# A change to a kernel

A Trainium2 kernel in raw Bass. Each change is traced through the code before it is run; then its result is given, and at the end why.

## The inputs

From the reference program:

~~~python
kernel_name = 'mk_xattn_ffn_d4_seqx_r8_e91ff7'
~~~

The reference program's inputs, by name, type and shape:

~~~text
x: float32 [128, 64, 128]
ctx_1024: float32 [128, 64, 128]
mask_Bx1xSxS2_if1: int32 [128, 1, 64, 64]
mask_Bx1x1xS2_bk0: bool [128, 1, 1, 64]
mask_Bx1xSxS2_ik1: int32 [128, 1, 64, 64]
mask_BxSxS2_ik1: int32 [128, 64, 64]
L0_xattn_W_q: float32 [128, 128]
L0_xattn_b_q: float32 [128]
L0_xattn_W_k: float32 [128, 128]
L0_xattn_b_k: float32 [128]
L0_xattn_W_v: float32 [128, 128]
L0_xattn_b_v: float32 [128]
L0_xattn_W_o: float32 [128, 128]
L0_xattn_b_o: float32 [128]
L0_ffn_gate_w: float32 [128, 8]
L0_ffn_gate_b: float32 [8]
L0_ffn_expert_w: float32 [8, 128, 128]
L0_ffn_expert_b: float32 [8, 128]
L1_xattn_Wq: float32 [128, 128]
L1_xattn_Wk: float32 [128, 128]
L1_xattn_Wv: float32 [128, 128]
L1_xattn_Wo: float32 [128, 128]
L1_xattn_rel_bias: float32 [16, 32]
L1_ffn_gate_w: float32 [2, 128]
L1_ffn_w1: float32 [2, 128, 512]
L1_ffn_b1: float32 [2, 512]
L1_ffn_w2: float32 [2, 512, 128]
L1_ffn_b2: float32 [2, 128]
L1_ffn_sw1: float32 [128, 512]
L1_ffn_sb1: float32 [512]
L1_ffn_sw2: float32 [512, 128]
L1_ffn_sb2: float32 [128]
L2_xattn_Wq: float32 [128, 128]
L2_xattn_bq: float32 [128]
L2_xattn_Wk: float32 [128, 128]
L2_xattn_bk: float32 [128]
L2_xattn_Wv: float32 [128, 128]
L2_xattn_bv: float32 [128]
L2_xattn_Wo: float32 [128, 128]
L2_xattn_bo: float32 [128]
L2_ffn_router_w: float32 [7, 128]
L2_ffn_routing_bias: float32 [7]
L2_ffn_sw1: float32 [352, 128]
L2_ffn_sw2: float32 [128, 352]
L2_ffn_sw3: float32 [352, 128]
L2_ffn_ew1: float32 [7, 352, 128]
L2_ffn_ew2: float32 [7, 128, 352]
L2_ffn_ew3: float32 [7, 352, 128]
L3_xattn_gamma: float32 [128]
L3_xattn_beta: float32 [128]
L3_ffn_Wq: float32 [4, 128, 128]
L3_ffn_bq: float32 [4, 128]
L3_ffn_Wk: float32 [4, 128, 128]
L3_ffn_bk: float32 [4, 128]
L3_ffn_Wv: float32 [4, 128, 128]
L3_ffn_bv: float32 [4, 128]
L3_ffn_Wg1: float32 [128, 128]
L3_ffn_bg1: float32 [128]
L3_ffn_Wg2: float32 [128, 4]
L3_ffn_bg2: float32 [4]
L3_ffn_Wo: float32 [128, 128]
L3_ffn_bo: float32 [128]
~~~

## The kernel

This version passes the check below. Parts that the changes do not touch are left out, as marked.

~~~python
from contextlib import ExitStack
import itertools
import math
import numpy as np
import concourse.bass as bass
from concourse import mybir
ALU = mybir.AluOpType
ACT = mybir.ActivationFunctionType
AX = mybir.AxisListType
F32 = mybir.dt.float32
F32R = mybir.dt.float32r
BF16 = mybir.dt.bfloat16
# ... lines 13 to 15 left out
S = 64
B2 = 2
H = 16
# ... lines 19 to 24 left out
def wait(eng, sem, n, last=None):
    if isinstance(n, int):
        if last is not None:
            n = min(n, last)
        if n <= 0:
            return
    eng.wait_ge(sem, n)
# ... lines 32 to 44 left out
def allocate(c, nc, ctx, NT):
# ... lines 46 to 53 left out
    c.ident_bf = c.sb("ident_bf", [P, P], BF16)
    c.head_of_row = c.sb("head_of_row", [P, 4])
    c.batch_of_row = c.sb("batch_of_row", [P, P], BF16)
def load_x(c, x_dram, parts, sems, rel=None, first=None):
# ... lines 58 to 61 left out
    with ExitStack() as ctx:
# ... lines 63 to 65 left out
        if rel:
            table = ctx.enter_context(c.nc.sbuf_tensor("rel_table", [H, 32], F32))
            line = ctx.enter_context(c.nc.sbuf_tensor("rel_line", [H, 2 * S], F32))
            flip = ctx.enter_context(c.nc.sbuf_tensor("rel_flip_f32", [P, P], F32))
# ... lines 70 to 81 left out
        def _(act):
            if rel:
                act.dma_start(table[:, :], rel["dram"]).then_inc(loaded, 16)
# ... lines 85 to 91 left out
        def _(pool):
# ... lines 93 to 96 left out
            run(pool.tensor_copy(c.ident_bf[:, :], c.ident[:, :]))
            run(pool.memset(c.head_of_row[:, :], 1.0))
            run(pool.memset(c.batch_of_row[:, :], 1.0))
# ... lines 100 to 105 left out
            for g in range(4):
                part = c.batch_of_row[32 * g:32 * g + 32, :]
# ... lines 108 to 111 left out
            if rel:
                run = chain(pool, flipped)
                run(pool.memset(flip[:, :], 0.0))
                for total in (S - 1, S - 1 + S, S - 1 + P):
                    run(pool.affine_select(out=flip[:, :], in_=flip[:, :], compare_op=ALU.not_equal, fill=1.0,
                                           base=-total, pattern=[[1, P]], channel_multiplier=1))
                run(pool.tensor_copy(rel["flip"][:, :], flip[:, :]))
                pool.wait_ge(lined, len(runs))
                pool.dma_start(rel["scratch"], line[:, :]).then_inc(written, 16)
# ... lines 121 to 124 left out
        def _(dve):
            if rel:
# ... lines 127 to 137 left out
def spread_relative(sp, rel, spread):
    for b in range(B2):
        sp.dma_start(rel["bias"][S * b:S * b + S, :, :],
                     bass.AP(rel["scratch"].tensor, 0, [[1, S], [2 * S, H], [1, S]])).then_inc(spread, 16)
def split_relative(pool, rel, spread, made):
    bias, high, parts = rel["bias"], rel["high"], rel["parts"]
# ... lines 144 to 149 left out
class Scales:
    def __init__(self, c, name, sems, den=None, times=None, tiles=None):
        self.tiles = slice(0, tiles or c.NT)
# ... lines 153 to 209 left out
def attention(c, name, sems, w, mask=None, key_mask=False, rel=None, scale=1.0, ctxT=None, q_bias=None, k_bias=None,
# ... lines 211 to 214 left out
    masked = mask is not None
    with ExitStack() as ctx:
        sb = lambda n, shape, dt=F32: ctx.enter_context(nc.sbuf_tensor(f"{name}_{n}", shape, dt))
        pb = lambda n, shape: ctx.enter_context(nc.psum_tensor(f"{name}_{n}", shape, F32))
# ... lines 219 to 232 left out
        PT = sb("probs_T", [P, 2, 8, P])
# ... lines 234 to 236 left out
        if masked:
# ... lines 238 to 240 left out
        psS = pb("S", [P, 4, 512])
# ... lines 242 to 247 left out
        mask_loaded = [sem(f"mask_loaded{r}") for r in range(RING)] if masked else []
        xhat_made, xT_done, xT_kept = sem("xhat_made"), sem("xT_done"), sem("xT_kept")
        qk_done, qk_kept, v_done, v_kept = sem("qk_done"), sem("qk_kept"), sem("v_done"), sem("v_kept")
        wide_made, mask_made, s_done = sem("wide_made"), sem("mask_made"), sem("s_done")
        max_made, less_made = sem("max_made"), sem("less_made")
# ... lines 253 to 264 left out
        if ready:
            others, CH = slice(ready, NT), 8
# ... lines 267 to 280 left out
        def _(sp):
            def step(i, r):
# ... lines 283 to 291 left out
                for u, s in at(i, r, 0):
# ... lines 293 to 295 left out
                    if masked:
                        wait(sp, mask_made, u - 3)
# ... lines 298 to 308 left out
                run_steps(sp, NT, DEPTH, RING, step)
                if ready:
                    sp.wait_ge(c.written, 16)
                for dst, src in late:
                    sp.dma_start(dst, src).then_inc(late_landed, 16)
                if late:
                    sp.wait_ge(late_landed, 16 * len(late))
                if split:
                    sp.wait_ge(split_stored, 16 * EXPERTS)
            else:
                for u in range(0, NT, GT):
                    sp.wait_ge(x_summed, u + GT)
                    sp.dma_start(out[u * P:(u + GT) * P, :].rearrange("(t p) d -> p t d", p=P), c.x[:, u:u + GT, :]
                                 ).then_inc(stored, 16)
                sp.wait_ge(stored, 16 * (NT // GT))
        @block.gpsimd
        def _(pool):
            if key_mask:
                pool.memset(M_raw[:, :, :, :], 1).then_inc(mask_filled, 1)
            pool.memset(Vb[:, :, :, :, :, :], 0.0).then_inc(zeroed, 1)
            pool.wait_ge(zeroed, 1)
            pool.memset(Vb[0:S, :, :, :, 0, DH:DH + 1], 1.0).then_inc(zeroed, 1)
            pool.memset(Vb[S:P, :, :, :, 1, DH:DH + 1], 1.0).then_inc(zeroed, 1)
            pool.wait_ge(zeroed, 3)
            def step(i, r):
                if masked:
                    for u, s in at(i, r, 2):
                        wait(pool, mask_loaded[s], turns(u, s, 64))
                        wait(pool, s_done, u - 3)
                if moe:
                    for u, s in at(i, r, 1):
                        wait(pool, xhat_made, u + 1)
                for u, s in at(i, r, 3):
                    wait(pool, qk_kept, u + 1)
                    wait(pool, s_done, u - 3)
                    pool.tensor_tensor(
                        wide[:, s],
                        flat[:, s, :].rearrange("p (b n) -> p b n", b=B2).unsqueeze(2).broadcast_to([P, B2, 4, S]),
                        c.head_of_row[:, :].unsqueeze(1).unsqueeze(3).broadcast_to([P, B2, 4, S]),
                        ALU.mult).then_inc(wide_made, 1)
                if not moe:
                    for u, s in at(i, r, 0):
                        wait(pool, xT_done, u - 3)
                        scales.ready(pool, u)
                        pool.tensor_scalar(xhat[:, s, :], c.x[:, u, :], c.rstd[:, bass.ds(u, 1)],
                                           c.nmr[:, bass.ds(u, 1)], ALU.mult, ALU.add).then_inc(xhat_made, 1)
                if ready and i == ready - 1:
                    wait(pool, rest_made, 1)
                if masked:
                    for u, s in at(i, r, 2):
                        pool.tensor_scalar(Mb[:, s], M_raw[:, s], 0.0, MASKED, ALU.is_equal, ALU.mult
                                           ).then_inc(mask_made, 1)
                if out_bias is not None:
                    for u, s in at(i, r, 1):
                        pool.tensor_tensor(c.x[:, u, :], c.x[:, u, :], out_bias, ALU.add).then_inc(x_based, 1)
                if split and i % 8 in (4, 5, 6) and i // 8 < EXPERTS:
                    e, q = i // 8, i % 8 - 4
                    piece = slice(q * PIECE, (q + 1) * PIECE)
                    if q == 0:
                        pool.wait_ge(raw_loaded, 16 * (e + 1))
                        wait(pool, split_stored, 16 * e)
                    pool.tensor_copy(halves[:, 0, piece], raw[:, piece]).then_inc(hi_made, 1)
                    pool.wait_ge(hi_made, 3 * e + q + 1)
                    pool.tensor_tensor(halves[:, 1, piece], raw[:, piece], halves[:, 0, piece], ALU.subtract
                                       ).then_inc(lo_made, 1)
            run_steps(pool, NT, DEPTH, RING, step)
            if gates:
                gate_constants(pool, gates, sem("gate_constants"), 4)
        @block.tensor
        def _(pe):
            def transposed(u, s, half):
                for gj in range(4):
                    h = 8 * half + 2 * gj
                    mm = pe.transpose(psPT[:, P * gj:P * gj + P],
                                      less[:, s % 2, h:h + 2, :].rearrange("p h k -> p (h k)"), c.ident[:, :])
                return mm
            def step(i, r):
                if isinstance(i, int) and 2 <= i < 6:
                    for _ in range(12):
                        pe.matmul(psO[:, 0:P], c.ident_bf[:, :], c.ident_bf[:, :], start=True, stop=True)
# ... lines 389 to 397 stand in the diff
                    else:
                        for b in range(B2):
                            for h in range(2):
                                mm = pe.matmul(psQKV[S * h:S * h + S, 256 + S * b:256 + S * b + S].rearrange(
                                    "p (g d) -> p g d", d=DH), xT[:, s, b * S:b * S + S],
                                               Wc[:, s, b, 2 * P:3 * P].rearrange(
                                                   "k (g h d) -> k g h d", g=8, h=2)[:, :, h, :],
# ... lines 405 to 412 stand in the diff
                                      rel["parts"][:, 4 * g:4 * g + 4, :].rearrange("p h k -> p (h k)"),
                                      start=True, stop=True, skip_group_check=True)
                    if masked:
                        for g in range(4):
                            rows = slice(32 * g, 32 * g + 32)
                            if key_mask:
                                pe.matmul(psS[:, g, 0:256], c.batch_of_row[rows, :],
                                          Mb[rows, s, 0, :].unsqueeze(1).broadcast_to([32, 4, S]),
                                          start=rel is None, stop=True, skip_group_check=True)
                                continue
                            for q in range(4):
                                pe.matmul(psS[32 * q:32 * q + 32, g, 0:256], c.ident_bf[rows, rows],
                                          Mb[rows, s, q, :].unsqueeze(1).broadcast_to([32, 4, S]),
                                          start=True, stop=True, skip_group_check=True,
                                          tile_position=(32 * g, 32 * q))
                    wait(pe, wide_made, u + 1)
                    for g in range(4):
                        for b in range(B2):
                            mm = pe.matmul(psS[S * b:S * b + S, g, 0:256],
                                           still[32 * g:32 * g + 32, s, S * b:S * b + S],
                                           wide[32 * g:32 * g + 32, s, b].rearrange("p j n -> p (j n)"),
                                           start=not masked, stop=True, skip_group_check=True)
                    mm.then_inc(s_done, 1)
                for u, s in at(i, r, 1):
                    wait(pe, xhat_made, u + 1)
                    wait(pe, xT_kept, u)
                    wait(pe, x_summed, u - 6)
                    pe.transpose(psTY[:, 0:P], xhat[:, s, :], c.ident[:, :]).then_inc(xT_done, 1)
                for u, s in at(i, r, 7):
                    wait(pe, on_made, u + 1)
                    pe.transpose(psO[:, ON:ON + P], On[:, s, :], c.ident[:, :]).then_inc(oT_done, 1)
                for u, s in at(i, r, 5):
                    wait(pe, less_made, u + 1)
                    wait(pe, pt1_kept, u)
                    transposed(u, s, 0).then_inc(pt0_done, 1)
                for u, s in at(i, r, 2):
                    wait(pe, xT_kept, u + 1)
                    wait(pe, qk_kept, u)
                    wait(pe, v_kept, u - 1)
                    if not moe:
                        wait(pe, ctx_loaded[s], turns(u, s, 16))
                    if moe:
                        wait(pe, wc_made, u + 1)
                        for o in (0, P):
                            for b in range(B2):
                                mm = pe.matmul(psQKV[:, o + S * b:o + S * b + S], Wc[:, s, b, o:o + P],
                                               xT[:, s, S * b:S * b + S], start=o == 0 and b == 0, stop=True,
                                               skip_group_check=True)
                    else:
                        pe.matmul(psQKV[:, 0:P], w["q"][:, 0, :], xT[:, s, :], start=True, stop=True,
                                  skip_group_check=True)
                        mm = pe.matmul(psQKV[:, P:2 * P], w["k"][:, 0, :], ctx_sb[:, s, :], start=False, stop=True,
                                       skip_group_check=True)
                    mm.then_inc(qk_done, 1)
                for u, s in at(i, r, 6):
                    wait(pe, oT_kept, u)
                    wait(pe, v_kept, u + 1)
                    wait(pe, pt1_kept, u + 1)
                    for gj in range(8):
                        for q in (0, 2, 1, 3):
                            rows = slice(32 * q, 32 * q + 32)
                            mm = pe.matmul(psO[rows, 18 * gj:18 * gj + 18], PT[:, s % 2, gj, rows],
                                           Vb[:, s, q // 2, gj].rearrange("p h d -> p (h d)"),
                                           start=gj == 0, stop=True, skip_group_check=True,
                                           tile_position=(0, 32 * q))
                    mm.then_inc(o_done, 1)
                for u, s in at(i, r, 7):
                    wait(pe, oT_kept, u + 1)
                    wait(pe, xT_kept, u + 7, NT)
                    wait(pe, x_summed, u)
                    pe.matmul(psTY[:, Y:Y + P], oT[:, s, :], w["o"][:, :], start=True, stop=True,
                              skip_group_check=True).then_inc(y_done, 1)
                for u, s in at(i, r, 5):
                    wait(pe, pt0_kept, u + 1)
                    transposed(u, s, 1).then_inc(pt1_done, 1)
            run_steps(pe, NT, DEPTH, RING, step)
        @block.scalar
        def _(act):
            if scales:
                scales.scalar(act)
            def step(i, r):
                if moe:
                    for u, s in at(i, r, 0):
                        _, first_at = nc.values_load_multi_w_load_instructions(
                            moe["at"][0:1, 0, bass.ds(B2 * u, B2)], engines=(mybir.EngineType.Activation,),
                            min_val=0, max_val=3 * 3 * P, skip_runtime_bounds_check_because=IN_RANGE)
                for u, s in at(i, r, 4):
                    if isinstance(u, int) and u == 0:
                        act.wait_ge(zeroed, 3)
                    wait(act, v_done, u + 1)
                    wait(act, o_done, u - 3)
                    for h in range(2):
                        if not moe:
                            for b in range(B2):
                                last = act.activation(
                                    Vb[S * h:S * h + S, s, b, :, h, 0:DH],
                                    psQKV[S * b:S * b + S, 256:384].rearrange(
                                        "p (g h d) -> p h g d", g=8, h=2)[:, h], ACT.Copy)
                            continue
                        last = act.activation(
                            Vb[S * h:S * h + S, s, :, :, h, 0:DH],
                            psQKV[S * h:S * h + S, 256:384].rearrange("p (b g d) -> p b g d", b=B2, g=8), ACT.Copy)
                    last.then_inc(v_kept, 1)
                if moe:
                    for u, s in at(i, r, 0):
                        wait(act, wc_made, u - 3)
                        act.activation(Wa[:, s, 0, :], w_all[:, bass.ds(first_at[0], 3 * P)], ACT.Copy,
                                       scale=moe["two"][:, 0, bass.ds(B2 * u, 1)])
                for u, s in at(i, r, 7):
                    wait(act, oT_done, u + 1)
                    wait(act, y_done, u - 3)
                    if moe:
                        for b in range(B2):
                            last = act.activation(oT[:, s, S * b:S * b + S], psO[:, ON + S * b:ON + S * b + S],
                                                  ACT.Identity, bias=moe["v_bias"][:, bass.ds(B2 * u + b, 1)])
                        last.then_inc(oT_kept, 1)
                    elif v_bias_col is not None:
                        act.activation(oT[:, s, :], psO[:, ON:ON + P], ACT.Identity, bias=v_bias_col
                                       ).then_inc(oT_kept, 1)
                    else:
                        act.activation(oT[:, s, :], psO[:, ON:ON + P], ACT.Copy).then_inc(oT_kept, 1)
                if not moe:
                    for u, s in at(i, r, 1):
                        wait(act, xT_done, u + 1)
                        wait(act, qk_done, u - 3)
                        act.activation(xT[:, s, :], psTY[:, 0:P], ACT.Copy).then_inc(xT_kept, 1)
                for u, s in at(i, r, 5):
                    wait(act, o_done, u - 1)
                    wait(act, pt0_done, u + 1)
                    act.activation(PT[:, s % 2, 0:4, :].rearrange("p g n -> p (g n)"), psPT[:, :], ACT.Exp
                                   ).then_inc(pt0_kept, 1)
                for u, s in at(i, r, 2):
                    wait(act, qk_done, u + 1)
                    wait(act, s_done, u - 3)
                    wait(act, wide_made, u - 3)
                    qd, kd = still, flat
                    if moe:
                        for b in range(B2):
                            cols = slice(S * b, S * b + S)
                            act.activation(qd[:, s, cols], psQKV[:, cols], ACT.Identity, scale=scale,
                                           bias=moe["q_bias"][:, bass.ds(B2 * u + b, 1)])
                            last = act.activation(kd[:, s, cols], psQKV[:, P + S * b:P + S * b + S], ACT.Identity,
                                                  bias=moe["k_bias"][:, bass.ds(B2 * u + b, 1)])
                        last.then_inc(qk_kept, 1)
                    elif q_bias is not None:
                        scales.ready(act, u, True)
                        act.activation(qd[:, s, :], psQKV[:, 0:P], ACT.Identity, scale=scale, bias=q_bias)
                        act.activation(kd[:, s, :], psQKV[:, P:2 * P], ACT.Identity, bias=k_bias).then_inc(qk_kept, 1)
                    else:
                        act.activation(qd[:, s, :], psQKV[:, 0:P], ACT.Copy)
                        act.activation(kd[:, s, :], psQKV[:, P:2 * P], ACT.Copy).then_inc(qk_kept, 1)
                if moe:
                    for u, s in at(i, r, 0):
                        act.activation(Wa[:, s, 1, :], w_all[:, bass.ds(first_at[1], 3 * P)], ACT.Copy,
                                       scale=moe["two"][:, 0, bass.ds(B2 * u + 1, 1)]).then_inc(wa_made, 1)
                for u, s in at(i, r, 5):
                    wait(act, pt1_done, u + 1)
                    act.activation(PT[:, s % 2, 4:8, :].rearrange("p g n -> p (g n)"), psPT[:, :], ACT.Exp
                                   ).then_inc(pt1_kept, 1)
                for u, s in at(i, r, 0) if moe else ():
                    wait(act, xT_done, u - 3)
                    act.activation(xhat[:, s, :], c.x[:, u, :], ACT.Identity, bias=c.nmr[:, bass.ds(u, 1)],
                                   scale=c.rstd[:, bass.ds(u, 1)]).then_inc(xhat_made, 1)
            run_steps(act, NT, DEPTH, RING, step)
        @block.vector
        def _(dve):
            if scales:
                scales.vector(dve)
            def step(i, r):
                for u, s in at(i, r, 4):
                    wait(dve, s_done, u + 1)
                    S4 = psS[:, :, 0:256].rearrange("p g (j k) -> p g j k", k=S)
                    dve.tensor_reduce(mx[:, s, :].rearrange("p (g j) -> p g j", j=4), S4, AX.X, ALU.max
                                      ).then_inc(max_made, 1)
                if moe:
                    for u, s in at(i, r, 1):
                        _, second_at = nc.values_load_multi_w_load_instructions(
                            moe["at"][0:1, 1, bass.ds(B2 * u, B2)], engines=(mybir.EngineType.DVE,),
                            min_val=0, max_val=3 * 3 * P, skip_runtime_bounds_check_because=IN_RANGE)
                        wait(dve, xT_done, u + 1)
                        wait(dve, v_done, u - 3)
                        dve.tensor_copy(xT[:, s, :], psTY[:, 0:P]).then_inc(xT_kept, 1)
                for u, s in at(i, r, 4):
                    wait(dve, max_made, u + 1)
                    wait(dve, pt1_done, u - 1)
                    S4 = psS[:, :, 0:256].rearrange("p g (j k) -> p g j k", k=S)
                    mx4 = mx[:, s, :].rearrange("p (g j) -> p g j", j=4)
                    dve.tensor_tensor(less[:, s % 2].rearrange("p (g j) k -> p g j k", j=4), S4,
                                      mx4.unsqueeze(3).broadcast_to([P, 4, 4, S]), ALU.subtract
                                      ).then_inc(less_made, 1)
                if moe:
                    for u, s in at(i, r, 1):
                        wait(dve, wa_made, u + 1)
                        for b in range(B2):
                            last = dve.scalar_tensor_tensor(
                                out=Wc[:, s, b, :], in0=w_all[:, bass.ds(second_at[b], 3 * P)],
                                scalar=moe["two"][:, 1, bass.ds(B2 * u + b, 1)], in1=Wa[:, s, b, :],
                                op0=ALU.mult, op1=ALU.add)
                        last.then_inc(wc_made, 1)
                for u, s in at(i, r, 6):
                    wait(dve, o_done, u + 1)
                    wait(dve, oT_done, u - 3)
                    Ov = psO[:, 0:144].rearrange("p (h d) -> p h d", d=DH + 1)
                    dve.reciprocal(rden[:, s, :].unsqueeze(2), Ov[:, :, DH:DH + 1]).then_inc(rden_made, 1)
                    wait(dve, rden_made, u + 1)
                    dve.tensor_tensor(On[:, s, :].rearrange("p (h d) -> p h d", d=DH), Ov[:, :, 0:DH],
                                      rden[:, s, :].unsqueeze(2).broadcast_to([P, H, DH]), ALU.mult
                                      ).then_inc(on_made, 1)
                for u, s in at(i, r, 7):
                    wait(dve, y_done, u + 1)
                    if out_bias is not None:
                        wait(dve, x_based, u + 1)
                    dve.tensor_tensor(c.x[:, u, :], psTY[:, Y:Y + P], c.x[:, u, :], ALU.add).then_inc(x_summed, 1)
                if not moe:
                    for u, s in at(i, r, 7):
                        wait(dve, x_summed, u + 1)
                        dve.bn_stats(c.stats[:, u, :], c.x[:, u, :]).then_inc(stats_made, 1)
                if ready and isinstance(i, int):
                    for q in chunks_at.get(i, ()):
                        dve.wait_ge(c.landed[q], 16)
                        for t in range(q * CH, q * CH + CH):
                            dve.bn_stats(c.stats[:, t, :], c.x[:, t, :]).then_inc(rest_stats, 1)
                    if i == 8:
                        dve.wait_ge(rest_stats, NT - ready)
                        rest.moments(dve, 0, 0)
                        rest.between(dve, 0)
                    if i == 9:
                        rest.total(dve, 0)
                        rest.variance(dve, 0)
                    if i == 10:
                        rest.seed(dve, 0)
                        rest.squared(dve, 0, 0)
                    if i == 11:
                        rest.scaled(dve, 0, 0)
                        rest.refined(dve, 0, 0, 0)
                    if i == 12:
                        rest.squared(dve, 0, 1)
                        rest.scaled(dve, 0, 1)
                    if i == 13:
                        rest.refined(dve, 0, 0, 1)
                        rest.squared(dve, 0, 2)
                    if i == 14:
                        rest.scaled(dve, 0, 2)
                        rest.refined(dve, 0, 0, 2)
                        rest.shift(dve, 0, 0)
            run_steps(dve, NT, DEPTH, RING, step)
            if not moe:
                dve.wait_ge(stats_made, NT)
def linear_attention(c, name, sems, w, mask, scale, ctxT, q_bias, k_bias, v_bias, out_bias, times):
    nc, NT = c.nc, c.NT
    DEPTH = 8
    FILL = 1e-9
    with ExitStack() as ctx:
        sb = lambda n, shape, dt=F32: ctx.enter_context(nc.sbuf_tensor(f"{name}_{n}", shape, dt))
        pb = lambda n, shape: ctx.enter_context(nc.psum_tensor(f"{name}_{n}", shape, F32))
        sem = lambda n: sems(f"{name}_{n}")
        xhat, xT = sb("xhat", [P, RING, P]), sb("xT", [P, RING, P])
        ctx_sb = sb("ctxT", [P, RING, P])
        flat, still = sb("flat", [P, RING, P]), sb("still", [P, RING, P])
        wide = sb("wide", [P, RING, B2, 4, S])
        Vj = sb("Vj", [P, RING, 4 * (P + DH)])
        M_raw = sb("mask_raw", [P, RING, S], I32)
        W = sb("weights", [P, RING, H, S])
        X, mark = sb("X", [P, 2, P]), sb("mark", [P, 1])
        psS, psX = pb("S", [P, 4, 512]), pb("psX", [P, B2, 512])
        psTQK, psVY = pb("TQK", [P, 512]), pb("VY", [P, 512])
        Q, K, Y = P, 2 * P, P
        ctx_loaded = [sem(f"ctx_loaded{r}") for r in range(RING)]
        mask_loaded = [sem(f"mask_loaded{r}") for r in range(RING)]
# ... lines 682 to 722 left out
        def _(pe):
            def step(i, r):
                if isinstance(i, int) and 1 <= i < 5:
                    for _ in range(24):
                        pe.matmul(psX[:, 0, 0:P], c.ident_bf[:, :], c.ident_bf[:, :], start=True, stop=True)
                for u, s in at(i, r, 5):
                    wait(pe, w_made, u + 1)
                for u, s in at(i, r, 4):
                    wait(pe, wide_made, u + 1)
                    for g in range(4):
                        for b in range(B2):
                            mm = pe.matmul(psS[S * b:S * b + S, g, 0:256],
# ... lines 735 to 737 left out
                    mm.then_inc(s_done, 1)
# ... lines 739 to 764 left out
                for u, s in at(i, r, 5):
                    if u >= NT - 3:
                        wait(pe, v_kept, u + 1)
                    for j in range(4):
                        for g in range(4):
                            for b in range(B2):
                                mm = pe.matmul(psX[32 * g:32 * g + 32, b, 0:S],
# ... lines 772 to 775 left out
                    mm.then_inc(pv_done, 1)
# ... lines 777 to 804 left out
        def _(dve):
            scales.vector(dve)
            def step(i, r):
                for u, s in at(i, r, 4):
# ... lines 809 to 812 left out
                    dve.copy_predicated(W[:, s].rearrange("p (g j) n -> p g j n", j=4),
                                        M_raw[:, s, :].unsqueeze(1).unsqueeze(1).broadcast_to([P, 4, 4, S]),
                                        psS[:, :, 0:256].rearrange("p g (j n) -> p g j n", n=S)).then_inc(w_made, 1)
# ... lines 816 to 868 left out
class Front:
    def __init__(self, c, name, ctx, sems, extra=0):
# ... lines 871 to 873 left out
        self.xh = ctx.enter_context(nc.sbuf_tensor(name + "_xh", [P, 2, N4], F32R))
        self.xl = ctx.enter_context(nc.sbuf_tensor(name + "_xl", [P, 2, N4], F32R))
        self.psT = ctx.enter_context(nc.psum_tensor(name + "_psT", [P, N4], F32))
# ... lines 877 to 910 left out
WIDE = 32
# ... lines 912 to 915 left out
def four_rows(pe, psR, wide, xT):
    for j in range(GT):
        mm = pe.matmul(psR[WIDE * j:WIDE * j + WIDE, 0:P], wide[:, :], xT[:, P * j:P * j + P], start=True, stop=True,
                       skip_group_check=True, tile_position=(0, WIDE * j))
    return mm
def gate_logits(c, name, sems, gate, bias, E, r):
    nc, NT, NG = c.nc, c.NT, c.NT // GT
    with ExitStack() as ctx:
        xT = ctx.enter_context(nc.sbuf_tensor(name + "_xT", [P, 2, N4], F32))
        wide = ctx.enter_context(nc.sbuf_tensor(name + "_wide", [P, WIDE], F32))
        rowsT = ctx.enter_context(nc.sbuf_tensor(name + "_rowsT", [P, 2, P], F32))
        psT = ctx.enter_context(nc.psum_tensor(name + "_psT", [P, 2, N4], F32))
        psR = ctx.enter_context(nc.psum_tensor(name + "_psR", [P, N4], F32))
# ... lines 929 to 1008 left out
def chosen_gates(c, name, sems, k, gate, bias, expert_w, expert_b, rel, E=8, THRESHOLD=0.1):
# ... lines 1010 to 1013 left out
    with ExitStack() as ctx:
# ... lines 1015 to 1018 left out
        psT = ctx.enter_context(nc.psum_tensor(name + "_psT", [P, 2, N4], F32))
        psL = ctx.enter_context(nc.psum_tensor(name + "_psL", [P, NC, N4], F32))
        psR = ctx.enter_context(nc.psum_tensor(name + "_psR", [P, N4], F32))
# ... lines 1022 to 1026 left out
        l_done, added, peaked, less_made, ex_made = (sem(n) for n in ("l_done", "added", "peaked", "less", "ex"))
# ... lines 1028 to 1040 left out
        def _(sp):
# ... lines 1042 to 1046 left out
            if rel:
                spread_relative(sp, rel, spread)
            sp.wait_ge(b_landed, 16 * CG * GT)
        @block.gpsimd
        def _(pool):
# ... lines 1052 to 1062 left out
            if rel:
                split_relative(pool, rel, spread, rel_made)
        @block.scalar
        def _(act):
            scales.scalar(act)
            for i in range(STEPS):
# ... lines 1069 to 1086 left out
                for q in chunk(i, CG + 4):
                    wait(act, less_made, q + 1)
# ... lines 1089 to 1119 left out
        def _(dve):
            scales.vector(dve)
            run = chain(dve, gates)
            for i in range(STEPS):
# ... lines 1124 to 1136 left out
                for q in chunk(i, CG + 3):
# ... lines 1138 to 1144 left out
                    dve.tensor_tensor(L, L, R.unsqueeze(2).broadcast_to([P, CT, E]), ALU.subtract
                                      ).then_inc(less_made, 1)
# ... lines 1147 to 1162 left out
def soft_moe(c, name, sems, k, later, E=8, HALF=4):
    nc, NT = c.nc, c.NT
    NP, CT = NT // 2, P // E
    with ExitStack() as ctx:
        sem = lambda n: sems(f"{name}_{n}")
        psA = ctx.enter_context(nc.psum_tensor(name + "_psA", [P, 2, HALF, P], F32))
        psD = ctx.enter_context(nc.psum_tensor(name + "_psD", [P, 4, HALF, P], F32))
        psB = ctx.enter_context(nc.psum_tensor(name + "_psB", [P, 2, GT, P], F32))
        parts = ctx.enter_context(nc.sbuf_tensor(name + "_parts", [P, 4, HALF, P], F32))
# ... lines 1172 to 1184 left out
        def _(pe):
            for t in range(NT):
                p, u, tok = t // 2, t // GT, slice(P * t, P * t + P)
                if t % GT == 0:
                    rows = slice(GT * E * (u % 4), GT * E * (u % 4) + GT * E)
                    wait(pe, bias_summed, u - 1)
                    pe.matmul(psB[:, u % 2].rearrange("p t n -> p (t n)"), k.wT[rows, t // CT, :],
                              k.eb[rows].rearrange("p t n -> p (t n)"), start=True, stop=True).then_inc(bias_done, 1)
# ... lines 1193 to 1208 left out
        def _(pool):
            for p in range(NP + 1):
                if p < NP:
                    two = slice(2 * (p % 2), 2 * (p % 2) + 2)
# ... lines 1213 to 1257 left out
def routed_relu(c, name, sems, gd, w1, b1, w2, out_bias, sorted_x=None, HC=4):
    nc, NT, NG = c.nc, c.NT, c.NT // GT
    UNITS = 3 * HC
    with ExitStack() as ctx:
        f = Front(c, name, ctx, sems)
        sb = lambda n, shape, dt=F32: ctx.enter_context(nc.sbuf_tensor(f"{name}_{n}", shape, dt))
        pb = lambda n, shape: ctx.enter_context(nc.psum_tensor(f"{name}_{n}", shape, F32))
# ... lines 1265 to 1288 left out
        def _(pe):
            def second(u, s, q):
# ... lines 1291 to 1293 left out
                mm = products(pe, psY[:, s, :], w2[0][:, q, :], w2[1][:, q, :], hh[:, q % 3, :], hl[:, q % 3, :],
                              first=q == 0, last=q == UNITS - 1)
                mm.then_inc(used, 1)
            def step(i, r):
                for q in range(UNITS):
# ... lines 1299 to 1311 left out
                    for u, s in at(i, r, 2):
                        if q < 3:
                            second(u, s, q + UNITS - 3)
                        if q == 4:
                            wait(pe, y_kept, u + 1)
                            wait(pe, summed, u * GT)
                            for k in range(GT):
                                mm = pe.transpose(psO[:, P * k:P * k + P], ysb[:, s, P * k:P * k + P],
                                                  c.ident[:, :])
                            mm.then_inc(o_done, 1)
# ... lines 1322 to 1423 left out
def clear_sorted(sp, sorted_x, zero, spare, cleared, PARTS=4):
    rows = sorted_x.shape[0] // PARTS
    for n in range(PARTS):
        sp.dma_start(sorted_x[n * rows:(n + 1) * rows, 0:P].rearrange("(t p) d -> p t d", p=P),
                     zero[:, :].unsqueeze(1).broadcast_to([P, rows // P, P])).then_inc(cleared, 16)
# ... lines 1429 to 1431 left out
def route_tokens(c, name, sems, r, E):
# ... lines 1433 to 1435 left out
    with ExitStack() as ctx:
# ... lines 1437 to 1442 left out
        before, one = sb("before", [P, P], BF16), sb("one", [P, P], BF16)
# ... lines 1444 to 1446 left out
        need, rows = sb("need", [P, E]), sb("rows", [P, E + 1])
# ... lines 1448 to 1486 left out
        def _(dve):
# ... lines 1488 to 1514 left out
            run(dve.tensor_scalar(rows[:, :], r.start[:, :], float(N4), None, ALU.mult))
            run(dve.tensor_tensor(mine, mine, rows[:, 0:E].unsqueeze(1).broadcast_to([P, NT, E]), ALU.add))
# ... lines 1517 to 1539 left out
def swiglu(c, name, sems, r, IP, E):
# ... lines 1541 to 1546 left out
    with ExitStack() as ctx:
        f = Front(c, name, ctx, sems, 1)
        sb = lambda n, shape, dt=F32: ctx.enter_context(nc.sbuf_tensor(f"{name}_{n}", shape, dt))
        pb = lambda n, shape: ctx.enter_context(nc.psum_tensor(f"{name}_{n}", shape, F32))
# ... lines 1551 to 1639 left out
        def _(pe):
            def step(i, r_):
                for q in range(IC):
                    for u, s in at(i, r_, 2):
# ... lines 1644 to 1651 left out
                        for ps, o in ((psA, 0), (psG, IP)):
                            cols = slice(o + q * P, o + q * P + P)
                            mm = products(pe, ps[:, z, :], wu_h[:, cols], wu_l[:, cols], f.xh[:, s, :], f.xl[:, s, :])
                        mm.then_inc(a_done, 1)
                    for u, s in at(i, r_, 3):
# ... lines 1657 to 1660 left out
                        cols = slice(2 * IP + q * P, 2 * IP + q * P + P)
                        products(pe, psY[:, s, :], wu_h[:, cols], wu_l[:, cols], hh[:, q, :], hl[:, q, :],
                                 first=q == 0, last=q == IC - 1).then_inc(used, 1)
                    if q == 1:
                        for u, s in at(i, r_, 1):
# ... lines 1666 to 1668 left out
                            for k in range(GT):
                                src = f.xhat[:, s, k, 0:P] if routed(u) else r.xhat[:, own_tiles(u) * GT + k, 0:P]
                                mm = pe.transpose(f.psT[:, P * k:P * k + P], src, c.ident[:, :])
                            mm.then_inc(f.xT_done, 1)
                        for u, s in at(i, r_, 4):
                            wait(pe, y_kept, u + 1)
                            wait(pe, o_kept, u)
                            for k in range(GT):
                                mm = pe.transpose(psO[:, P * k:P * k + P], yT[:, s, P * k:P * k + P], c.ident[:, :])
                            mm.then_inc(o_done, 1)
# ... lines 1679 to 1796 left out
def gather_attention(c, name, sems, r, ctx_dram, ctxT, mask, gamma, beta, scale):
# ... lines 1798 to 1804 left out
    with ExitStack() as octx:
        o_all = octx.enter_context(nc.sbuf_tensor(name + "_o_all", [P, NT, P + 1], F32))
        with ExitStack() as ctx:
            sb = lambda n, shape, dt=F32: ctx.enter_context(nc.sbuf_tensor(f"{name}_{n}", shape, dt))
            pb = lambda n, shape: ctx.enter_context(nc.psum_tensor(f"{name}_{n}", shape, F32))
# ... lines 1810 to 1820 left out
            psX, psS, psP, psO = (pb("X", [P, 2, 512]), pb("S", [P, 2, 512]), pb("P", [P, 2, 512]),
# ... lines 1822 to 1914 left out
            def _(pe):
                pe.wait_ge(ones_made, 1)
                pe.wait_ge(apart_made, B2)
                for i in range(NT + LAST):
# ... lines 1919 to 1922 left out
                    for u, s in at(i, 14):
# ... lines 1924 to 1927 left out
                        pe.matmul(psS[:, u % 2, 0:P], c.ident_bf[:, :], mb[:, u // GR % 2, u % GR, :],
                                  start=True, stop=False, skip_group_check=True)
                        pe.matmul(psS[:, u % 2, 0:P], xT[:, s, :], kT[:, s, :],
# ... lines 1931 to 1942 left out
            def _(act):
                for i in range(NT + 40):
                    for u, s in at(i, 15):
                        wait(act, max_made, u + 1)
                        wait(act, pT_done, u - 3)
                        act.activation(pr[:, s, :], psS[:, u % 2, 0:P], ACT.Exp, bias=less[:, s:s + 1]
# ... lines 1949 to 1975 left out
            def _(dve):
                for i in range(NT + 54):
# ... lines 1978 to 2023 left out
                    for u, s in at(i, 14):
                        wait(dve, s_done, u + 1)
                        wait(dve, p_made, u - 3)
                        dve.tensor_reduce(less[:, s:s + 1], psS[:, u % 2, 0:P], AX.X, ALU.max, negate=True
# ... lines 2028 to 2034 left out
                    for u, n in group_at(i, 11):
                        wait(dve, m_loaded, 16 * (n + 1))
                        wait(dve, s_done, u - GR)
                        for b in range(B2):
                            own = slice(S * b, S * b + S)
# ... lines 2040 to 2072 left out
def gate_constants(pool, moe, made, E):
# ... lines 2074 to 2076 left out
    for b in range(B2):
        for half in range(B2):
            run(pool.memset(moe["mean_of"][S * half:S * half + S, b:b + 1], 1.0 / S if half == b else 0.0))
# ... lines 2080 to 2083 left out
def mixture_gates(c, name, sems, wg1, bg1, wg2, bg2, bias_w, moe, scale, E=4, TOP_K=2):
    nc, NT = c.nc, c.NT
    NB = B2 * NT
    with ExitStack() as ctx:
        sb = lambda n, shape, dt=F32: ctx.enter_context(nc.sbuf_tensor(f"{name}_{n}", shape, dt))
        pb = lambda n, shape: ctx.enter_context(nc.psum_tensor(f"{name}_{n}", shape, F32))
        sem = lambda n: sems(f"{name}_{n}")
        mean_of, every, mean_rstd, earlier, place = (moe[n] for n in ("mean_of", "every", "mean_rstd", "earlier",
                                                                       "place"))
        K4 = NT // 4
        mean_nmr = sb("mean_nmr", [P, 4, K4, B2])
        rows, pooled, hidden = sb("pooled_rows", [P, P]), sb("pooled", [P, NB]), sb("hidden", [P, NB])
# ... lines 2096 to 2158 left out
        def _(pe):
# ... lines 2160 to 2163 left out
            for t in range(NT):
                q = t % 4
                mm = pe.matmul(psP[32 * q:32 * q + 32, 0:P], mean_rstd[:, 32 * t:32 * t + 32], c.x[:, t, :],
                               start=False, stop=t >= NT - 4, skip_group_check=True, tile_position=(0, 32 * q))
            mm.then_inc(pooled_done, 1)
            pe.wait_ge(rows_kept, 1)
            pe.transpose(psW[:, 0:P], rows[:, :], c.ident[:, :]).then_inc(turned, 1)
# ... lines 2171 to 2175 left out
            for j, where in enumerate((first, last)):
                mm = pe.matmul(psA[:, j * NB:(j + 1) * NB], where[:, 0:1].broadcast_to([NB, P]), c.ident[0:NB, 0:NB],
                               start=True, stop=True, skip_group_check=True)
            mm.then_inc(at_spread, 1)
            pe.wait_ge(two_made, 1)
            for j in range(2):
                mm = pe.matmul(psP[:, j * NB:(j + 1) * NB], two[:, j:j + 1].broadcast_to([NB, P]),
                               c.ident[0:NB, 0:NB], start=True, stop=True, skip_group_check=True)
            mm.then_inc(two_spread, 1)
# ... lines 2185 to 2187 left out
            for j in range(3):
                mm = pe.matmul(psB[:, j * P:j * P + NB], bias_w[:, j, :], wT[:, :], start=j == 0, stop=True,
                               skip_group_check=True)
            mm.then_inc(pe_done, 1)
        @block.scalar
        def _(act):
            act.wait_ge(pooled_done, 1)
            act.activation(rows[:, :], psP[:, 0:P], ACT.Copy).then_inc(rows_kept, 1)
# ... lines 2196 to 2218 left out
def program(nc, a, out, NT, stages):
    with ExitStack() as outer:
# ... lines 2221 to 2232 left out
        def stage(name):
# ... lines 2234 to 2237 left out
            def take(n, shape, src, dt=F32):
                t = sb(n, shape, dt)
                parts.append((t[tuple(slice(None) for _ in shape)], src))
# ... lines 2241 to 2247 left out
        def early(name):
# ... lines 2249 to 2252 left out
            def take(n, shape, src, dt=F32):
                t = sb(n, shape, dt)
                parts.append((t[tuple(slice(None) for _ in shape)], src))
# ... lines 2256 to 2267 left out
        if "L1a" in stages:
            sb, take, parts = early("L1a")
            w = projections(take, "L1_xattn_W{}")
            rel = {"flip": sb("flip", [P, P], F32R), "parts": sb("rel_parts", [P, H, S], F32R),
# ... lines 2272 to 2274 left out
            L1a_set = (w, rel)
# ... lines 2276 to 2299 left out
        if "L2f" in stages:
# ... lines 2301 to 2307 left out
            sorted_x = nc.dram_tensor("sorted_x", [GROUPS * N4, P + 1], F32, kind="Internal").ap()
# ... lines 2309 to 2330 left out
                   "earlier": sb("earlier", [B2 * NT, E, E]), "place": sb("place", [B2 * NT, E])}
# ... lines 2332 to 2354 left out
        if "L1a" in stages:
            free_semaphores()
            w, rel = L1a_set
            if "L0f" not in stages:
                with ExitStack() as pctx:
# ... lines 2360 to 2362 left out
                    def _(sp):
                        spread_relative(sp, rel, spread)
                    @block.gpsimd
                    def _(pool):
                        split_relative(pool, rel, spread, rel_made)
            attention(c, "L1a", sems, w, mask=a["mask1"], key_mask=True, rel=rel, ctxT=a["ctx_T"],
# ... lines 2369 to 2449 left out
def layout(inp):
# ... lines 2451 to 2466 left out
    I = inp["L2_ffn_sw1"].shape[0]
    IC = -(-I // P)
    rows = []
    for w1, w3, w2 in [*zip(inp["L2_ffn_ew1"], inp["L2_ffn_ew3"], inp["L2_ffn_ew2"]),
# ... lines 2471 to 2473 left out
        rows.append(np.concatenate([*up, down], axis=1))
    d["L2_ffn_w"] = np.concatenate(rows, axis=0)
# ... lines 2476 to 2488 left out
~~~

## The check

Each version is built for the chip and then run in the instruction-level simulator with its race detector on. The run must end, and the outputs must be finite and agree with the reference within bounds. A version can fail by a data race, a semaphore race, a deadlock, NaN or inf, wrong values, a read of memory that it has not written, or a refusal by the build. The simulator fills memory that was never written with NaN and refuses most reads of bytes that still belong to an earlier tile.

## Change 1, to the kernel above

~~~diff
--- before.py
+++ after.py
@@ -389,9 +389,6 @@
                 for u, s in at(i, r, 4):
                     wait(pe, qk_kept, u + 2, NT)
                     wait(pe, v_kept, u)
-                    if masked:
-                        wait(pe, mask_made, u + 1)
-                        wait(pe, less_made, u)
                     if not moe:
                         mm = pe.matmul(psQKV[:, 256:384], ctx_sb[:, s, :], w["v"][:, 0, :], start=True, stop=True,
                                        skip_group_check=True)
@@ -405,8 +402,9 @@
                                                start=b == 0, stop=True, skip_group_check=True)
                     mm.then_inc(v_done, 1)
                 for u, s in at(i, r, 4):
-                    if not masked:
-                        wait(pe, less_made, u)
+                    if masked:
+                        wait(pe, mask_made, u + 1)
+                    wait(pe, less_made, u)
                     if rel is not None:
                         for g in range(4):
                             pe.matmul(psS[:, g, 0:256], rel["flip"][:, :],
~~~

### Trace

1. Hunk one, tensor queue, phase 4: under `if masked:`, the waits `mask_made, u + 1` and `less_made, u` are removed from in front of the V matmul. Hunk two, same queue, the second phase-4 loop: `mask_made, u + 1` is now placed under `if masked:`, and `less_made, u` becomes unconditional. Touched by order only: the V matmul on `psQKV[..., 256:384]`, `v_done`, and the first writes to `psS`. No buffer, shape, bank or increment changes.

2. Which instructions lost a preceding wait? Between the old and new places stand only the V matmuls, either `ctx_sb[:, s, :]` by `w["v"]` or the moe form with `xT[:, s, ...]` and `Wc[:, s, b, 2 * P:3 * P]`, and `mm.then_inc(v_done, 1)`. With `masked` false the queue is identical to before. With `masked` true the V group may run earlier and everything from the second loop on sees the same waits.

3. Can the earlier V overwrite data still being read in `psQKV`? Its columns 256:384 are read only by ScalarE, which increments `v_kept`. Unit 0 needs nothing; unit 1 waits `v_kept` 1; unit 20 waits 20; unit NT-1 waits NT-1. Those waits stay in front. This closes on `wait(pe, v_kept, u)`.

4. Can it collide with ScalarE reading Q and K in the same bank, at columns 0:256? The PE step order puts phase 4 of u before phase 2 of u+2, so the newest QK issued is unit u+1. `wait(pe, qk_kept, u + 2, NT)` requires units 0..u+1 to be evacuated: 2 at u=0, 22 at u=20, NT at u=NT-2 and u=NT-1. That wait also stays. VectorE reads `psS`, `psO` and `psTY` here, never `psQKV`, so `less_made` did not guard this bank.

5. Are the accumulate bits disturbed? V with `start=True` clears the `psQKV` bank bits, then Q of u+2 has `start=True` and K `start=False`. PE matmuls start and complete in program order, as the TensorE page of the Trainium skill states, and that order is unchanged. `psS` is another tensor with its own banks, four of 512 fp32.

6. Are V's inputs ready? `ctx_sb` slot s: phase 2 of the same u already waited `ctx_loaded[s]` two steps earlier on this queue. `xT` was waited by `xT_kept, u + 1` and `Wc` by `wc_made, u + 1`, both in phase 2. Neither mask nor `less` is an operand.

7. Does an earlier `v_done` release someone too soon? ScalarE waits `v_done, u + 1` and `o_done, u - 3` before writing `Vb[..., s, ...]`. Slot s was last read by PV of u-4, counted by `o_done` u-3, so at u=4 it needs 1 and at u=20 it needs 17. It closes there, with `zeroed` 3 for the first trip. VectorE in moe waits `v_done, u - 3` before `xT` slot reuse; the increment sits on the last V matmul, which reads that slot last. The SP load conditions for `ctx_sb` are left out; if they count `v_done`, it still means the read is complete, and if they count a later PE event, V still precedes that event.

8. Is `psS` still protected? Unit u's first write is the `rel["flip"]` matmul, the mask matmul or, unmasked, the S matmul. All now follow `wait(pe, less_made, u)`. At u=0 it returns; at u=1 it needs 1, meaning the subtract of unit 0 has read `psS`; at NT-1 it needs NT-1. `less_made` follows `max_made` through `wait(dve, max_made, u + 1)`, so both VectorE reads are finished.

9. Is `Mb` written before its matmul? `wait(pe, mask_made, u + 1)` precedes both mask forms. Pool's reuse of `Mb[:, s]` waits `s_done, u - 3`, and `s_done` follows the mask matmuls in PE order. Mask reload waits `mask_made, u - 3`, a Pool event untouched by the move.

10. Could a cycle or semaphore race arise? A wait moved later past V only lets V and `v_done` come sooner; `mask_made` and `less_made` chains need nothing newly delayed. Each of these semaphores keeps the same sole incrementing engine, and no threshold changed. No deadlock follows.

11. Nothing found leads to a failure. The riskiest new access is V of unit u entering `psQKV` while the previous subtract is still running; `wait(pe, qk_kept, u + 2, NT)` and `wait(pe, v_kept, u)` cover that bank, and `wait(pe, less_made, u)` still stands before `psS`. The forecast is a pass.

Verdict before the run: it passes the check (chance of passing: 96 in 100).

### Result

The version passed the check. It also gave the right result on a Trainium2 chip.

## Why change 1 passed

A near version failed with a data race:

~~~text
PsumBankConflict: PSUM bank conflict (core 0): PE WRITE(L0a_S) and the earlier DVE READ(L0a_S) both use PSUM bank 0, partitions 0-31, and nothing orders them: the earlier instruction is DVE instruction #78 and engine PE is only synchronized with DVE instructions through #52.
Prior Instruction I-8585 : DVE TensorTensor wait:S[L0a_max_made]>=1 out=[dt.float32@L0a_less_max_set:[[2048, 128], [1, 1024]]] in=[dt.float32@L0a_S_set:[[2048, 128], [512, 4], [1, 256]], dt.float32@L0a_mx_set:[[64, 128], [1, 16], [0, 64]]] op=AluOpType.subtract  update:S[L0a_less_made]++1
[cut]
~~~

From that version to this one (the hunks that bear on the fault; 3 others are left out):

~~~diff
--- before.py
+++ after.py
@@ -390,7 +390,4 @@
                     wait(pe, qk_kept, u + 2, NT)
                     wait(pe, v_kept, u)
-                    if masked:
-                        wait(pe, mask_made, u + 1)
-                        wait(pe, less_made, u - 1)
                     if not moe:
                         mm = pe.matmul(psQKV[:, 256:384], ctx_sb[:, s, :], w["v"][:, 0, :], start=True, stop=True,
@@ -406,10 +403,10 @@
                     mm.then_inc(v_done, 1)
                 for u, s in at(i, r, 4):
-                    if not masked:
-                        wait(pe, less_made, u - 1)
-                    half = slice(256 * (s % 2), 256 * (s % 2) + 256)
+                    if masked:
+                        wait(pe, mask_made, u + 1)
+                    wait(pe, less_made, u)
                     if rel is not None:
                         for g in range(4):
-                            pe.matmul(psS[:, g, half], rel["flip"][:, :],
+                            pe.matmul(psS[:, g, 0:256], rel["flip"][:, :],
                                       rel["parts"][:, 4 * g:4 * g + 4, :].rearrange("p h k -> p (h k)"),
                                       start=True, stop=True, skip_group_check=True)
@@ -597,5 +594,5 @@
                     wait(dve, max_made, u + 1)
                     wait(dve, pt1_done, u - 1)
-                    S4 = psS[:, :, 256 * (s % 2):256 * (s % 2) + 256].rearrange("p g (j k) -> p g j k", k=S)
+                    S4 = psS[:, :, 0:256].rearrange("p g (j k) -> p g j k", k=S)
                     mx4 = mx[:, s, :].rearrange("p (g j) -> p g j", j=4)
                     dve.tensor_tensor(less[:, s % 2].rearrange("p (g j) k -> p g j k", j=4), S4,
~~~

`psS` is `[P, 4, 512]` in fp32, so each `g` is one 2 KiB bank. The risk is unit u's first `psS` write meeting VectorE's subtract of unit u-1. The change takes `less_made` away from in front of the V matmul, but V writes only `psQKV`, kept by `wait(pe, qk_kept, u + 2, NT)` and `wait(pe, v_kept, u)`. Before every `psS` matmul, masked or not, still stands `wait(pe, less_made, u)`; the mask matmuls also follow `wait(pe, mask_made, u + 1)`. The reduce is covered too, since the subtract waits for `max_made`.

The near version waited `less_made, u - 1` and split `psS` by `256 * (s % 2)`. Both halves lie in the same bank. At u=1 its wait is for 0 and returns at once, so PE may write while the subtract of unit 0 reads. The message names that reader: the subtract that reads `L0a_S_set` and writes `L0a_less_max_set`, waiting `L0a_max_made` >= 1, DVE instruction #78, with PE synchronized only through #52. It names bank 0 and partitions 0-31; that the writer is a unit 1 matmul is likely. The deciding rule, in the PSUM page and the message, goes by bank and 32-partition quadrant, not by column. With threshold u, PE waits for 1 at u=1.

The trace in hindsight. The forecast was right. Step 8 decided it: `less_made` at u still precedes the first `psS` write, giving 0, 1 and NT-1 at units 0, 1 and NT-1. Steps 3 and 4 close the newly early V matmul on `v_kept` and `qk_kept`; their counts 2, 22 and NT recompute correctly. Step 7 touched the left-out SP loads of `ctx_sb` and argued both cases for their wait. Its slot distance of 4 rests on `RING`, whose value is not printed. The pass settles both doubts for this input; the chip result agrees.

To carry over. When a wait is moved past a matmul or its threshold altered, check that it still precedes every write to the PSUM bank the other engine reads, and count that wait by bank and quadrant, since column halves of one bank do not separate two engines.
